# A change to a kernel

A Trainium2 kernel in raw Bass. Each change is traced through the code before it is run; then its result is given, and at the end why.

## The kernel

This version passes the check below. Parts that the changes do not touch are left out, as marked.

~~~python
from contextlib import ExitStack
import numpy as np
import concourse.bass as bass
from concourse import mybir
ALU = mybir.AluOpType
ACT = mybir.ActivationFunctionType
F32 = mybir.dt.float32
F32R = mybir.dt.float32r
BF16 = mybir.dt.bfloat16
I32 = mybir.dt.int32
AX_X = mybir.AxisListType.X
P = 128
BANK = 512
SLAB = 256
EPS = 1e-5
MASKED = -2e38
class SbufPlan:
    def __init__(self, nc, start, end):
        self.nc, self.at, self.end = nc, start, end
    def tile(self, name, shape, dtype=F32):
        size = {F32: 4, F32R: 4, I32: 4, BF16: 2}[dtype]
        for n in shape[1:]:
            size *= n
        t = self.nc.alloc_sbuf_tensor_at(name, list(shape), dtype, offset=self.at)
        self.at += (size + 31) // 32 * 32
        assert self.at <= self.end, (name, self.at, self.end)
        return t
    def pair(self, name, shape):
        return self.tile(name + "_hi", shape, F32R), self.tile(name + "_lo", shape, F32R)
# ... lines 30 to 32 left out
):
    TOK, DM = x.shape
# ... lines 35 to 37 left out
    HD = Wq.shape[1]
    DH = P
    NH = HD // DH
    INTER = gate_idx_T.shape[1]
    NLUT = lut.shape[0]
    NT = TOK // P
    KD = DM // P
    CT = DI // P
    NB = TOK // BANK
    FM = (INTER + P - 1) // P
    FREM = INTER - (FM - 1) * P
    NP = NH // 2
    SCALE = float(1.0 / np.sqrt(np.float32(DH)))
    assert R == P and NT == 8 and KD == 2 and CT == 4 and NB == 2 and NS == 16 and NLUT == 16
    MW = [min(P, INTER - m * P) for m in range(FM)]
    with ExitStack() as ctx:
        sem = lambda name: ctx.enter_context(nc.semaphore(name))
        psum = ctx.enter_context(nc.psum_tensor("psum", [P, 8, BANK], F32))
# ... lines 56 to 58 left out
        ident = keep.tile("ident", [P, P])
# ... lines 60 to 65 left out
        stats = keep.tile("stats", [P, NT, 6])
        mean_var = keep.tile("mean_var", [P, NT, 2])
        var_eps = keep.tile("var_eps", [P, NT])
        rstd = keep.tile("rstd", [P, NT])
# ... lines 70 to 80 left out
        bo_row = keep.tile("bo_row", [P, DM])
        lut_row = keep.tile("lut_row", [P, NLUT])
        lut_step = keep.tile("lut_step", [P, NLUT // 2])
        res = keep.tile("res", [P, NT, DM])
        xn_at = keep.at
        xn = keep.tile("xn", [P, NT, DM])
# ... lines 87 to 139 left out
        wgu = fw.pair("wgu", [P, KD, 2 * INTER])
        wdn = fw.pair("wdn", [P, FM, DM])
# ... lines 142 to 146 left out
        HALF = TOK // 2
        HTOK = TOK // NH
        HH = HALF // HTOK
# ... lines 150 to 153 left out
        neg_max, row_sum, row_inv = (ap_.tile(n, [P, NH, NT]) for n in ("neg_max", "row_sum", "row_inv"))
        ap_.at = max(ap_.at, fp.at)
        w_raw = ap_.tile("w_raw", [P, KD, 2 * DH])
        wk = ap_.pair("wk", [P, KD, 2 * DH])
        wv = ap_.pair("wv", [P, KD, 2 * DH])
        wo = ap_.pair("wo", [P, 2, DM])
        first = ap_.at
        q = [ap_.pair(f"q{i}", [P, TOK]) for i in range(2)]
        pT = ap_.pair("pT", [P, NT, SLAB])
        qstage0 = cursor(first, ap_.at).tile("qstage0", [P, HH, NH, HTOK])
# ... lines 164 to 171 stand in the diff
        wgu_dram = [nc.dram_tensor(f"wgu_dram{i}", [P, KD, 2 * INTER], F32, kind="Internal").ap() for i in range(2)]
        wdn_dram = [nc.dram_tensor(f"wdn_dram{i}", [P, FM, DM], F32, kind="Internal").ap() for i in range(2)]
# ... lines 174 to 181 stand in the diff
        out_stored = sem("out_stored")
        spilled = [sem(f"spilled{i}") for i in range(3)]
        dve_own = sem("dve_own")
        act_own = sem("act_own")
        pool_own = sem("pool_own")
        ln_stats, ln_mv, ln_rstd, ln_xn, ln_turned, ln_hi, ln_lo = (
            sem(n) for n in ("ln_stats", "ln_mv", "ln_rstd", "ln_xn", "ln_turned", "ln_hi", "ln_lo"))
        win_hi, win_x_lo, win_z_lo = sem("win_hi"), sem("win_x_lo"), sem("win_z_lo")
        mw_hi, mw_lo = sem("mw_hi"), sem("mw_lo")
        bits_done, act_picks, pool_picks, weight_picked, weight_hi, weight_lo = (
            sem(n) for n in ("bits_done", "act_picks", "pool_picks", "weight_picked", "weight_hi", "weight_lo"))
        small_done = sem("small_done")
        (xz_made, tap_mid, conv_done, tanh_done, gated, xc_hi, xc_lo, xd_made, xd_hi, xd_lo, dtp_made,
         softp_done, relu_done, dt_done, dtu_done, row_made, row_copied, decay_done, drive_done, scanned,
         weighed, y_added, y_read, inner_f, inner_hi, inner_a_lo, inner_b_lo, op_made, res1) = (
            sem(n) for n in (
# ... lines 198 to 201 left out
        gu_made, f_tanhed, f_gated, f_mult, hid_hi, hid_lo, dn_made, f_res = (
# ... lines 203 to 212 left out
        def product(e, acc, pairs, first=True, last=True):
            n = len(pairs)
            for i, ((wh, wl), (mh, ml)) in enumerate(pairs):
                e.matmul(acc, wh, mh, start=first and i == 0, stop=False)
                e.matmul(acc, wh, ml, start=False, stop=False)
                mm = e.matmul(acc, wl, mh, start=False, stop=last and i == n - 1)
            return mm
        def cut(pair, *ix):
            return tuple(t[ix] for t in pair)
        def split_hi_pool(e, hi, src):
            return e.tensor_scalar(hi, src, 1.0, 0.0, ALU.mult, ALU.add)
        def split_lo(e, lo, src, hi):
            return e.tensor_tensor(lo, src, f32(hi), ALU.subtract)
        builds = []
        for kt in range(KD):
# ... lines 228 to 254 left out
        first_units = [("Q", a, c) for a in range(2) for c in range(NH)]
        first_units += [("K", 0, s) for s in range(NB)] + [("V", 0, t) for t in range(NT // 2)]
        last_units = [("O", NP - 1, t) for t in range(NT // 2)]
        all_units = list(first_units)
        units_at = {}
        for n in range(NH * NT):
            units_at[n] = step_units(n)
            all_units += units_at[n]
        all_units += last_units
        unit_no = {u: k for k, u in enumerate(all_units)}
        hi_no = {u: k for k, u in enumerate(u for u in all_units if u[0] in "KV")}
        wq_chunk = lambda u: u[1] * 4 + u[2] // 4
# ... lines 267 to 274 stand in the diff
            return [(b, min(b + 4, i + 1)) for b in range(0, i + 1, 4)]
        def turned_before(n):
            h, i = divmod(n, NT)
            return 12 * h + (i if i <= 4 else 4 + 2 * (i - 4))
        split_order = [("wk", 0), ("wv", 0)] + [(w, r + (w != "wo")) for r in range(NP) for w in ("wk", "wv", "wo")
                                                if r + (w != "wo") < NP]
        split_no = {k: 2 * n + 2 for n, k in enumerate(split_order)}
        def load_ffn_weights(e, f):
            for i in range(2):
                e.dma_start(f32(wgu[i][:]), wgu_dram[i]).then_inc(ld["wgu"], 16)
            if f == 0:
                e.wait_ge(inner_f, CT)
            for i in range(2):
# ... lines 288 to 304 stand in the diff
            name, r = split_order[n]
            if n >= 1:
                e.wait_ge(w_split, 2 * n)
            cols = slice(r * 2 * DH, (r + 1) * 2 * DH)
            src = Wo[cols, :] if name == "wo" else (Wk if name == "wk" else Wv)[:, cols]
            e.dma_start(w_raw[:], src.rearrange("(k p) n -> p k n", p=P)).then_inc(ld["w"], 16)
        def load_indices(e, b):
            _, _, src, parts, cols = builds[b]
            e.dma_start(idx_t[b % 2][0:parts, 0:cols], src).then_inc(ld[f"idx{b % 2}"], 16)
        @block.sync
        def _(e):
            e.dma_start(res[:], x_t).then_inc(ld["x"], 16)
            e.dma_start(win_raw[:], W_in.rearrange("(k p) n -> p k n", p=P)).then_inc(ld["win"], 16)
            with nc.allow_non_contiguous_dma(reason="small vectors"):
                e.dma_start(lut_row[:], lut.rearrange("(o n) -> o n", o=1).broadcast_to([P, NLUT])).then_inc(ld["lut"], 16)
                load_indices(e, 0)
                e.dma_start(convw[:], conv_w.rearrange("(c p) o k -> p c (o k)", p=P)).then_inc(ld["small"], 16)
                e.dma_start(convb[:], conv_b.rearrange("(c p) -> p c", p=P)).then_inc(ld["small"], 16)
                load_indices(e, 1)
                e.dma_start(wx_raw[:], W_x.rearrange("(c p) n -> p c n", p=P)).then_inc(ld["wx"], 16)
                e.dma_start(wdt_raw[:], W_dt).then_inc(ld["wdt"], 16)
                e.dma_start(wout_raw[:], W_out.rearrange("(c p) n -> p c n", p=P)).then_inc(ld["wout"], 16)
                for t, v in ((bdt, b_dt), (dskip, D)):
                    e.dma_start(t[:], v.rearrange("(c p) -> p c", p=P)).then_inc(ld["scan"], 16)
                e.dma_start(alog[:], A_log.rearrange("(c p) s -> p c s", p=P)).then_inc(ld["scan"], 16)
                for t, v in ((bq_t, bq), (bk_t, bk), (bv_t, bv)):
                    e.dma_start(t[:], v.rearrange("(c p) -> p c", p=P)).then_inc(ld["bias"], 16)
                e.dma_start(bo_row[:], bo.rearrange("(o n) -> o n", o=1).broadcast_to([P, DM])).then_inc(ld["bias"], 16)
            for b in range(2, NBUILD + 3):
# ... lines 334 to 336 left out
                if b >= 3:
                    dram, where, _, parts, cols = builds[b - 3]
                    e.wait_ge(weight_lo, b - 2)
                    for i, t in enumerate(built[b % 3]):
                        e.dma_start(dram[i][where], f32(t[0:parts, 0:cols])).then_inc(spilled[b % 3], 16)
            all_spilled(e)
            e.wait_ge(y_added, 4 * NS)
            load_ffn_weights(e, 0)
            e.wait_ge(op_made, NT)
            load_wq(e, 0)
# ... lines 347 to 360 stand in the diff
                if n % 3 == 0 and 2 * (n // 3) + 1 < NH:
                    load_q(e, 2 * (n // 3) + 1)
                if n % 3 == 2 and 2 * (n // 3) + 2 < NH:
                    load_q(e, 2 * (n // 3) + 2)
            e.wait_ge(q_stored, 32)
            load_ffn_weights(e, 1)
            for i in range(NT):
# ... lines 368 to 384 stand in the diff
                if m in (0, CT):
                    e.wait_ge(win_hi, 1 + m // CT)
                    e.wait_ge(win_z_lo if m else win_x_lo, 1)
                if 3 <= m < 3 + CT:
# ... lines 389 to 391 left out
                for n in range(NB):
                    if m == 0:
                        e.wait_ge(ln_lo, 2 * n + 2)
                    mm = product(e, psum[:, slot(m) + n], [
                        (cut(win, slice(None), k, slice(m * P, (m + 1) * P)),
                         cut(xnT, slice(None), k, slice(n * BANK, (n + 1) * BANK))) for k in range(KD)])
                mm.then_inc(xz_made, 1)
            e.wait_ge(mw_hi, 2)
            e.wait_ge(mw_lo, 2)
            for m, (a, b) in enumerate(((0, R), (R, R + 2 * NS))):
# ... lines 402 to 406 left out
                for n in range(NB):
                    mm = product(e, psum[0:b - a, slot(2 * CT + m) + n], [
# ... lines 409 to 411 left out
            for c in range(CT):
# ... lines 413 to 420 left out
                for n in range(NB):
                    mm = product(e, psum[:, slot(2 * CT + 2 + c) + n], [
# ... lines 423 to 425 left out
            def row(b):
# ... lines 427 to 434 left out
                for n in range(NB):
                    for part in range(2):
                        mm = e.matmul(psum[:, 4 + 2 * w + n],
# ... lines 438 to 440 left out
                mm.then_inc(row_made, 1)
# ... lines 442 to 444 left out
            for j in range(4 * NS):
# ... lines 446 to 449 left out
                for n in range(NB):
                    mm = e.matmul(psum[:, 2 * c + n], ident[:], state[j % 4][:, n * BANK:(n + 1) * BANK],
                                  start=s % NS == 0, stop=s % NS == NS - 1)
                mm.then_inc(y_added, 1)
                if j + 6 < 4 * NS:
                    row(j + 6)
            e.wait_ge(mw_hi, 3)
            e.wait_ge(mw_lo, 3)
            e.wait_ge(inner_a_lo, 2)
            e.wait_ge(inner_b_lo, 2)
# ... lines 460 to 469 stand in the diff
            Q = 2 * FM
            def gate_up(k):
                n, m = divmod(k, FM)
                if k >= 3:
                    e.wait_ge(f_mult, Q * f + k - 2)
                if m == 0:
                    e.wait_ge(ln_lo, 4 * (2 * f + 1) + 2 * n + 2)
                for g in range(2):
                    mm = product(e, psum[0:MW[m], 2 * (k % 3) + g], [
                        (cut(wgu, slice(None), kt, slice(g * INTER + m * P, g * INTER + m * P + MW[m])),
                         cut(xnT, slice(None), kt, slice(n * BANK, (n + 1) * BANK))) for kt in range(KD)])
                mm.then_inc(gu_made, 1)
            def down(i):
                n = i // 4
                e.wait_ge(hid_lo, Q * f + (n + 1) * FM)
                if i >= 2:
                    e.wait_ge(f_res, NT * f + i - 1)
                mm = product(e, psum[:, 6 + i % 2, 0:DM], [
                    (cut(hid[n], slice(0, MW[m]), m, slice((i % 4) * P, (i % 4 + 1) * P)),
                     cut(wdn, slice(0, MW[m]), m, slice(None))) for m in range(FM)])
                mm.then_inc(dn_made, 1)
            e.wait_ge(ld["wgu"], 32 * (f + 1))
            for k in range(FM + 2):
                gate_up(k)
            e.wait_ge(ld["wdn"], 64 * (f + 1))
            for i in range(4):
# ... lines 496 to 502 stand in the diff
                kind, a, b = u
                k = unit_no[u]
                acc = psum[:, unit_bank(k)]
                if bank_free(k):
                    e.wait_ge(unit_done, bank_free(k))
# ... lines 508 to 516 stand in the diff
                    mm = product(e, acc, [
                        (cut(wk, slice(None), kt, slice((a % 2) * P, (a % 2 + 1) * P)),
                         cut(xnT, slice(None), kt, slice(b * BANK, (b + 1) * BANK))) for kt in range(KD)])
                elif kind == "V":
                    e.wait_ge(w_split, split_no[("wv", a)])
                    for t in range(2):
                        mm = product(e, acc[:, t * SLAB:(t + 1) * SLAB], [
                            (cut(xnT, slice(None), kt, slice((2 * b + t) * P, (2 * b + t + 1) * P)),
                             cut(wv, slice(None), kt, slice(None))) for kt in range(KD)])
                else:
                    e.wait_ge(w_split, split_no[("wo", a)])
                    if b == 0:
                        e.wait_ge(oT_lo, 8 * (a + 1))
                    for t in range(2):
                        mm = product(e, acc[:, t * SLAB:(t + 1) * SLAB], [
                            (cut(oT[a % 2], slice(None), hh, slice((2 * b + t) * P, (2 * b + t + 1) * P)),
                             cut(wo, slice(None), hh, slice(None))) for hh in range(2)])
                mm.then_inc(unit_made, 1)
            def scores(n):
# ... lines 536 to 542 left out
                for b in range(0, width, BANK):
# ... lines 544 to 546 left out
                    mm = product(e, acc[:, 0:w], [
                        (cut(q[h % 2], slice(None), slice(i * P, (i + 1) * P)),
                         cut(kT[h % 2], slice(None), slice(b, b + w)))], last=not diagonal)
                    if diagonal:
                        mm = e.matmul(acc[:, w - P:w], ident_b[:], causal_b[:], start=False, stop=True)
                mm.then_inc(scored, 1)
            def turn(n):
                h, i = divmod(n, NT)
                e.wait_ge(normed, n + 1)
                if n == 0:
                    e.wait_ge(unit_done, len(first_units))
                for g, (a, b) in enumerate(groups(i)):
# ... lines 559 to 561 left out
                    for j in range(a, b):
                        mm = e.transpose(psum[:, 4 + t % 2, (j - a) * P:(j - a + 1) * P],
                                         probs[n % 2][:, j * P:(j + 1) * P], ident[:])
                    mm.then_inc(turned, 1)
            def values(n):
# ... lines 567 to 569 left out
                if i == 1:
                    e.wait_ge(unit_done, unit_no[("V", h // 2, NT // 2 - 1)] + 1)
                if s >= 1:
                    e.wait_ge(oT_lo, s)
                acc = psum[:, 6, 0:SLAB]
                vh = lambda j: cut(v2[h // 2 % 2], slice(None), j, slice((h % 2) * DH, (h % 2 + 1) * DH))
# ... lines 576 to 583 stand in the diff
                turn(n)
                if n + 2 < NH * NT:
                    scores(n + 2)
                for u in units_at[n]:
# ... lines 588 to 614 stand in the diff
            def tap(m):
                e.wait_ge(xz_made, m + 1)
                if m >= 2:
                    e.wait_ge(gated, m - 1)
                nc.scalar.activation(taps[m % 2][:], two(m), ACT.Identity, bias=convb_half[:, m:m + 1],
# ... lines 620 to 629 left out
            def xc_high(m):
                e.wait_ge(gated, m + 1)
                nc.scalar.activation(inner[0][:, m], xc[:, m], ACT.Copy).then_inc(xc_hi, 1)
# ... lines 633 to 672 left out
            def row(b):
# ... lines 674 to 677 left out
                dst = (b_row, c_row)[w][s % 3]
# ... lines 679 to 717 left out
        def weight_high(e, b):
# ... lines 719 to 722 left out
            nc.scalar.activation(built[b % 3][0][0:parts, 0:cols], picked[b % 3][0:parts, 0:cols],
                                 ACT.Copy).then_inc(weight_hi, 1)
        def act_ffn(e, f):
            Q = 2 * FM
            for k in range(Q):
                n, m = divmod(k, FM)
                w = MW[m]
                e.wait_ge(gu_made, Q * f + k + 1)
                if k >= 2:
                    e.wait_ge(f_gated, Q * f + k - 1)
                nc.scalar.activation(f_tanh[k % 2][0:w], psum[0:w, 2 * (k % 3)], ACT.Tanh,
# ... lines 734 to 739 stand in the diff
            e.wait_ge(f_mult, 2 * FM * f + k + 1)
            nc.scalar.activation(hid[n][0][0:MW[m], m], f_prod[k % 2][0:MW[m]], ACT.Copy,
                                 scale=0.5).then_inc(hid_hi, 1)
        def unit_target(u, part):
            kind, a, b = u
            if kind == "K":
                return kT[a % 2][part][:, b * BANK:(b + 1) * BANK]
            return v2[a % 2][part][:, 2 * b:2 * b + 2].rearrange("p t c -> p (t c)")
        def act_attention(e):
            def unit(u):
                kind, a, b = u
                if kind not in "KV":
                    return
                k = unit_no[u]
                e.wait_ge(unit_made, k + 1)
                acc = psum[:, unit_bank(k)]
                if kind == "K":
                    nc.scalar.activation(unit_target(u, 0), acc, ACT.Identity,
                                         bias=bk_t[:, a:a + 1]).then_inc(unit_hi, 1)
                else:
                    nc.scalar.activation(unit_target(u, 0), acc, ACT.Copy).then_inc(unit_hi, 1)
# ... lines 761 to 769 left out
            def turned_hi(n):
                h, i = divmod(n, NT)
                for g, (a, b) in enumerate(groups(i)):
                    t = turned_before(n) + g
                    e.wait_ge(turned, t + 1)
                    dst, src = turned_views(n, t, a, b)
                    nc.scalar.activation(dst[0], src, ACT.Copy).then_inc(pT_hi, 1)
            def value_hi(n):
                s = n // 2
                e.wait_ge(pv_made, s + 1)
# ... lines 780 to 790 stand in the diff
                    exp(n + 2)
                for u in units_at[n]:
                    unit(u)
                if n % 2:
                    value_hi(n)
        def turned_views(n, t, a, b):
            c = (n % 2) * P
            dst = [p[:, a:b, c:c + P] for p in pT]
            src = psum[:, 4 + t % 2, 0:(b - a) * P].rearrange("p (j c) -> p j c", c=P)
            return dst, src
        def value_views(s):
            h, g = divmod(s, NT // 2)
            dst = [t[:, h % 2, g * SLAB:(g + 1) * SLAB] for t in oT[h // 2 % 2]]
            return dst, psum[:, 6, 0:SLAB]
        @block.scalar
        def _(e):
            e.wait_ge(ld["win"], 16)
            for cols in (slice(0, DI), slice(DI, 2 * DI)):
                nc.scalar.activation(win[0][:, :, cols], win_raw[:, :, cols], ACT.Copy).then_inc(win_hi, 1)
            act_layer_norm(e, 0)
            e.wait_ge(ld["wx"], 16)
            nc.scalar.activation(wx[0][:], wx_raw[:], ACT.Copy).then_inc(mw_hi, 1)
            e.wait_ge(ld["wdt"], 16)
            nc.scalar.activation(wdt[0][:], wdt_raw[:], ACT.Copy).then_inc(mw_hi, 1)
# ... lines 815 to 840 stand in the diff
            e.wait_ge(ln_hi, 4 * L + g + 1)
            src, dst = turn_views(g)
            nc.vector.tensor_tensor(dst[1], src, f32(dst[0]), ALU.subtract).then_inc(ln_lo, 1)
        def dve_bits(e, b):
            dram, where, src, parts, cols = builds[b]
            a = lambda t: t[0:parts, 0:cols]
            e.wait_ge(ld[f"idx{b % 2}"], 16 * (b // 2 + 1))
# ... lines 848 to 853 left out
        def dve_build(e, b):
            if b + 1 < NBUILD:
                dve_bits(e, b + 1)
            dram, where, src, parts, cols = builds[b]
# ... lines 858 to 869 left out
        def dve_mamba(e):
# ... lines 871 to 881 left out
            def gate(m):
                e.wait_ge(tanh_done, m + 1)
                src = taps[m % 2][:] if m < CT else two(m)
                dst = xc[:, m] if m < CT else sz2[m - CT]
# ... lines 886 to 944 left out
            def silu_gate(c):
                e.wait_ge(y_read, c + 1)
                nc.vector.scalar_tensor_tensor(out=dtu[:, c], in0=dtu[:, c], scalar=0.5, in1=sz2[c],
                                               op0=ALU.mult, op1=ALU.mult).then_inc(inner_f, 1)
# ... lines 949 to 960 left out
                    silu_gate(j - 2 * NS - 2)
            for c in (2, 3):
                skip(c)
                silu_gate(c)
# ... lines 965 to 973 stand in the diff
            def down(i):
                e.wait_ge(dn_made, NT * f + i + 1)
                nc.vector.tensor_tensor(res[:, i], res[:, i], psum[:, 6 + i % 2, 0:DM], ALU.add).then_inc(f_res, 1)
            for k in range(Q):
                n, m = divmod(k, FM)
                w = MW[m]
                e.wait_ge(f_tanhed, Q * f + k + 1)
                if k >= 2:
                    e.wait_ge(f_mult, Q * f + k - 1)
                nc.vector.scalar_tensor_tensor(out=f_gate[k % 2][0:w], in0=f_tanh[k % 2][0:w], scalar=1.0,
                                               in1=psum[0:w, 2 * (k % 3)], op0=ALU.add,
                                               op1=ALU.mult).then_inc(f_gated, 1)
                e.wait_ge(f_gated, Q * f + k + 1)
                if k >= 2:
                    e.wait_ge(hid_lo, Q * f + k - 1)
                nc.vector.tensor_tensor(f_prod[k % 2][0:w], f_gate[k % 2][0:w], psum[0:w, 2 * (k % 3) + 1],
                                        ALU.mult).then_inc(f_mult, 1)
                if k >= 1:
                    hid_low(e, f, k - 1)
# ... lines 993 to 1001 stand in the diff
            e.wait_ge(hid_hi, 2 * FM * f + k + 1)
            nc.vector.scalar_tensor_tensor(out=hid[n][1][0:w, m], in0=f_prod[k % 2][0:w], scalar=0.5,
                                           in1=f32(hid[n][0][0:w, m]), op0=ALU.mult,
                                           op1=ALU.subtract).then_inc(hid_lo, 1)
        def dve_attention(e):
            def unit(u):
                kind, a, b = u
                k = unit_no[u]
                acc = psum[:, unit_bank(k)]
                if kind == "Q":
                    e.wait_ge(unit_made, k + 1)
                    nc.vector.tensor_scalar(qstage[a][:, :, b], acc.rearrange("p (h t) -> p h t", t=HTOK), bq_t[:, b:b + 1], SCALE,
                                            ALU.add, ALU.mult).then_inc(unit_done, 1)
                elif kind == "O":
                    e.wait_ge(unit_made, k + 1)
                    if a == 0:
                        e.wait_ge(bo_added, NT)
                    else:
                        e.wait_ge(unit_done, unit_no[("O", a - 1, b)] + 1)
                    both = res[:, 2 * b:2 * b + 2].rearrange("p t c -> p (t c)")
                    nc.vector.tensor_tensor(both, both, acc, ALU.add).then_inc(unit_done, 1)
                else:
                    e.wait_ge(unit_hi, hi_no[u] + 1)
                    hi = f32(unit_target(u, 0))
                    if kind == "K":
                        nc.vector.scalar_tensor_tensor(out=unit_target(u, 1), in0=acc, scalar=bk_t[:, a:a + 1],
                                                       in1=hi, op0=ALU.add, op1=ALU.subtract).then_inc(unit_done, 1)
                    else:
                        nc.vector.tensor_tensor(unit_target(u, 1), acc, hi, ALU.subtract).then_inc(unit_done, 1)
# ... lines 1031 to 1040 left out
            def turned_lo(n):
                h, i = divmod(n, NT)
                for g, (a, b) in enumerate(groups(i)):
                    t = turned_before(n) + g
                    e.wait_ge(pT_hi, t + 1)
                    dst, src = turned_views(n, t, a, b)
                    nc.vector.tensor_tensor(dst[1], src, f32(dst[0]), ALU.subtract).then_inc(pT_lo, 1)
            def value_lo(n):
                s = n // 2
                e.wait_ge(oT_hi, s + 1)
                dst, src = value_views(s)
# ... lines 1052 to 1061 stand in the diff
                inverse(n)
            for n in range(NH * NT):
                turned_lo(n)
                if n + 2 < NH * NT:
                    row_max(n + 2)
                for u in units_at[n]:
                    unit(u)
                if n + 2 < NH * NT:
# ... lines 1070 to 1077 stand in the diff
            dve_layer_norm(e, 0, lambda i: (ld["x"], 16))
            e.wait_ge(win_hi, 1)
            split_lo(nc.vector, win[1][:, :, 0:DI], win_raw[:, :, 0:DI], win[0][:, :, 0:DI]).then_inc(win_x_lo, 1)
            e.wait_ge(ld["lut"], 16)
            pairs = lut_row[:].rearrange("p (a b) -> p a b", b=2)
            nc.vector.tensor_tensor(lut_step[:], pairs[:, :, 1], pairs[:, :, 0], ALU.subtract).then_inc(small_done, 1)
            dve_bits(e, 0)
            e.wait_ge(ld["small"], 32)
            nc.vector.tensor_scalar(convw_half[:], convw[:], 0.5, None, ALU.mult).then_inc(dve_own, 1)
            own[0] += 1
            nc.vector.tensor_scalar(convb_half[:], convb[:], 0.5, None, ALU.mult).then_inc(small_done, 1)
            e.wait_ge(consts_made, 3)
            nc.vector.tensor_copy(ident_r[:], ident[:]).then_inc(consts_cast, 1)
# ... lines 1091 to 1101 stand in the diff
            for g in range(NT // 2):
                two = slice(2 * g, 2 * g + 2)
                e.wait_ge(ln_mv, NT * L + 2 * g + 2)
                nc.gpsimd.tensor_scalar(var_eps[:, two], mean_var[:, two, 1], 1.0, EPS,
                                        ALU.mult, ALU.add).then_inc(pool_own, 1)
                pown[0] += 1
                e.wait_ge(pool_own, pown[0])
                nc.gpsimd.tensor_tensor(rstd[:, two], var_eps[:, two], half_neg[:, two], ALU.pow).then_inc(ln_rstd, 1)
        pown = [0]
        def pool_lo(e, lo, src, hi, s):
            split_lo(nc.gpsimd, lo, src, hi).then_inc(s, 1)
        def pool_attention(e):
            def split(name, r):
                pair = {"wk": wk, "wv": wv, "wo": wo}[name]
                e.wait_ge(ld["w"], 8 * split_no[(name, r)])
                if r >= 1:
                    last = {"wk": ("K", 2 * r - 1, NB - 1), "wv": ("V", r - 1, NT // 2 - 1),
                            "wo": ("O", r - 1, NT // 2 - 1)}[name]
                    e.wait_ge(unit_made, unit_no[last] + 1)
                split_hi_pool(nc.gpsimd, pair[0][:], w_raw[:]).then_inc(w_split, 1)
# ... lines 1122 to 1137 stand in the diff
                src = q_raw[h % 2][:, :, pc * tok:(pc + 1) * tok].rearrange("p c t -> p t c")
                hi, lo = (t[:, pc * SLAB:(pc + 1) * SLAB].rearrange("p (t c) -> p t c", c=NH) for t in q[h % 2])
                split_hi_pool(nc.gpsimd, hi, src).then_inc(q_hi, 1)
                e.wait_ge(q_hi, npc * h + pc + 1)
                split_lo(nc.gpsimd, lo, src, hi).then_inc(q_split, 1)
            def norm(n):
                h, i = divmod(n, NT)
                e.wait_ge(inv_done, n + 1)
                pr = probs[n % 2][:, 0:(i + 1) * P]
                nc.gpsimd.tensor_scalar(pr, pr, row_inv[:, h, i:i + 1], 0.0, ALU.mult, ALU.add).then_inc(normed, 1)
            split_wq(0)
# ... lines 1149 to 1156 stand in the diff
            norm(0)
            norm(1)
            for n in range(NH * NT):
                h, i = divmod(n, NT)
                r, st = h // 2, (h % 2) * NT + i
                if n + 2 < NH * NT:
                    norm(n + 2)
                if i < TOK // SLAB and h + 1 < NH:
                    q_piece(h + 1, i)
                if st == 4 and r + 1 < NP:
# ... lines 1167 to 1172 left out
        def _(e):
            nc.gpsimd.memset(ident[:], 0.0).then_inc(pool_own, 1)
            nc.gpsimd.memset(causal[:], 0.0).then_inc(pool_own, 1)
            nc.gpsimd.memset(half_neg[:], -0.5).then_inc(consts_made, 1)
# ... lines 1177 to 1185 left out
            for b in range(NBUILD + 2):
# ... lines 1187 to 1196 left out
                if b >= 2:
# ... lines 1198 to 1200 left out
                    src = built[(b - 2) % 3]
# ... lines 1202 to 1256 left out
~~~

## The check

Each version is built for the chip and then run in the instruction-level simulator with its race detector on. The run must end, and the outputs must be finite and agree with the reference within bounds. A version can fail by a data race, a semaphore race, a deadlock, NaN or inf, wrong values, a read of memory that it has not written, or a refusal by the build. The simulator fills memory that was never written with NaN and refuses most reads of bytes that still belong to an earlier tile.

## Change 1, to the kernel above

~~~diff
--- before.py
+++ after.py
@@ -164,8 +164,8 @@
         first = ap_.at
         oT = [ap_.pair(f"oT{i}", [P, 2, TOK]) for i in range(2)]
         wqp = cursor(first, ap_.at)
-        wq_raw = wqp.tile("wq_raw", [P, KD, BANK])
-        wq = [wqp.pair(f"wq{i}", [P, KD, BANK]) for i in range(2)]
+        wq_raw = [wqp.tile(f"wq_raw{i}", [P, KD, BANK]) for i in range(2)]
+        wq = [wqp.pair(f"wq{i}", [P, KD, BANK]) for i in range(3)]
         qstage = [qstage0, cursor(late).tile("qstage1", [P, HH, NH, HTOK])]
         q_raw = [xn[:, i * NT // 2:(i + 1) * NT // 2].rearrange("p t c -> p (t c)").rearrange(
             "p (c t) -> p c t", c=NH) for i in range(2)]
@@ -174,8 +174,10 @@
         q_dram = nc.dram_tensor("q_dram", [NH, P, NH * HTOK], F32, kind="Internal").ap()
         ld = {n: sem("ld_" + n) for n in (
             "x", "win", "small", "scan", "lut", "bias", "wx", "wdt", "wout", "idx0", "idx1",
-            "wgu", "wdn", "w", "wq", "q0", "q1")}
+            "wgu", "wdn", "w", "wq0", "wq1", "q0", "q1")}
         q_stored = sem("q_stored")
+        q_start_stored = sem("q_start_stored")
+        wq_hi = sem("wq_hi")
         consts_made = sem("consts_made")
         ones_made = sem("ones_made")
         consts_cast = sem("consts_cast")
@@ -267,8 +269,10 @@
         def unit_bank(k):
             if k < 2 * NH:
                 return k % 6
-            middle = len(first_units) <= k < len(all_units) - len(last_units)
-            return 7 if middle else 4 + k % 4
+            if k < len(first_units):
+                return 4 + k % 4
+            into_last = k - len(all_units) + len(last_units)
+            return 7 if into_last < 0 else into_last
         def bank_free(k):
             return max((j + 1 for j in range(k) if unit_bank(j) == unit_bank(k)), default=0)
         def groups(i):
@@ -288,17 +292,19 @@
                 e.dma_start(f32(wdn[i][:, 0:FM - 1]), wdn_dram[i][:, 0:FM - 1]).then_inc(ld["wdn"], 16)
                 e.dma_start(f32(wdn[i][0:FREM, FM - 1]), wdn_dram[i][0:FREM, FM - 1]).then_inc(ld["wdn"], 16)
         def load_wq(e, k):
-            if k >= 1:
-                e.wait_ge(wq_split, 2 * k)
-            e.dma_start(wq_raw[:], Wq[:, (k % 4) * BANK:(k % 4 + 1) * BANK].rearrange(
-                "(k p) n -> p k n", p=P)).then_inc(ld["wq"], 16)
-        def store_q(e, half):
+            if k >= 2:
+                e.wait_ge(wq_split, k - 1)
+            e.dma_start(wq_raw[k % 2][:], Wq[:, (k % 4) * BANK:(k % 4 + 1) * BANK].rearrange(
+                "(k p) n -> p k n", p=P)).then_inc(ld[f"wq{k % 2}"], 16)
+        def store_q(e, half, a, b, signal):
             e.wait_ge(unit_done, unit_no[("Q", half, NH - 1)] + 1)
-            e.dma_start(q_dram.rearrange("h p n -> p h n")[:, half * HH:(half + 1) * HH],
-                        qstage[half][:].rearrange("p h c t -> p h (c t)")).then_inc(q_stored, 16)
+            e.dma_start(q_dram.rearrange("h p n -> p h n")[:, half * HH + a:half * HH + b],
+                        qstage[half][:, a:b].rearrange("p h c t -> p h (c t)")).then_inc(signal, 16)
         def load_q(e, h):
-            e.wait_ge(q_stored, 16 * (h // HH + 1))
-            if h >= 2:
+            if h < 2:
+                e.wait_ge(q_start_stored, 16)
+            else:
+                e.wait_ge(q_stored, 16 * (h // HH + 1))
                 e.wait_ge(q_split, 4 * (h - 1))
             e.dma_start(q_raw[h % 2].rearrange("p c t -> p (c t)"), q_dram[h]).then_inc(ld[f"q{h % 2}"], 16)
         def load_w(e, n):
@@ -347,14 +353,14 @@
             load_w(e, 0)
             load_wq(e, 1)
             load_w(e, 1)
-            for k in range(2, 8):
+            for k in range(2, 2 * NH // 4):
                 load_wq(e, k)
-                if k == 6:
-                    store_q(e, 0)
-            load_w(e, 2)
+            store_q(e, 0, 0, 2, q_start_stored)
             load_q(e, 0)
             load_q(e, 1)
-            store_q(e, 1)
+            store_q(e, 0, 2, HH, q_stored)
+            load_w(e, 2)
+            store_q(e, 1, 0, HH, q_stored)
             load_q(e, 2)
             for n in range(3, len(split_order)):
                 load_w(e, n)
@@ -368,17 +374,15 @@
                 e.wait_ge(f_res, NT + i + 1)
                 e.dma_start(out_t[:, i], res[:, i]).then_inc(out_stored, 16)
             e.wait_ge(out_stored, 16 * NT)
-        def pe_layer_norm(e, L):
-            e.wait_ge(consts_made, 2)
-            for g in range(NT // 2):
-                e.wait_ge(ln_xn, NT * L + 2 * g + 2)
-                if g >= 2:
-                    e.wait_ge(ln_lo, 4 * L + g - 1)
-                for t in range(2):
-                    for k in range(KD):
-                        mm = e.transpose(psum[:, 6 + g % 2, (2 * t + k) * P:(2 * t + k + 1) * P],
-                                         xn[:, 2 * g + t, k * P:(k + 1) * P], ident[:])
-                mm.then_inc(ln_turned, 1)
+        def turn_normed(e, L, g):
+            e.wait_ge(ln_xn, NT * L + 2 * g + 2)
+            if g >= 2:
+                e.wait_ge(ln_lo, 4 * L + g - 1)
+            for t in range(2):
+                for k in range(KD):
+                    mm = e.transpose(psum[:, 6 + g % 2, (2 * t + k) * P:(2 * t + k + 1) * P],
+                                     xn[:, 2 * g + t, k * P:(k + 1) * P], ident[:])
+            mm.then_inc(ln_turned, 1)
         def pe_mamba(e):
             slot = lambda n: 2 * (n % 3)
             for m in range(2 * CT):
@@ -460,10 +464,14 @@
             for i in range(NT):
                 if i >= 4:
                     e.wait_ge(res1, i - 3)
-                mm = product(e, psum[:, 4 + i % 4, 0:DM], [
+                mm = product(e, psum[:, i % 4, 0:DM], [
                     (cut(inner, slice(None), c, slice(i * P, (i + 1) * P)), cut(wout, slice(None), c, slice(None)))
                     for c in range(CT)])
                 mm.then_inc(op_made, 1)
+                if i in (4, 6):
+                    turn_normed(e, 1, i // 2 - 2)
+            turn_normed(e, 1, 2)
+            turn_normed(e, 1, 3)
         def dtin_cut(n):
             return tuple(t[:, 0, n * BANK:(n + 1) * BANK] for t in dtin)
         def pe_ffn(e, f):
@@ -496,7 +504,12 @@
                 down(i)
             for k in range(FM + 2, Q):
                 gate_up(k)
+                if f == 0 and k == FM + 3:
+                    turn_normed(e, 2, 0)
+                    turn_normed(e, 2, 1)
             for i in range(4, NT):
+                if f == 0 and i < 6:
+                    e.wait_ge(ln_lo, 8 + i - 3)
                 down(i)
         def pe_attention(e):
             def unit(u):
@@ -508,9 +521,9 @@
                 if kind in "QKV":
                     e.wait_ge(ln_lo, 8 + (2 * a + 2 if kind == "Q" else 4))
                 if kind == "Q":
-                    e.wait_ge(wq_split, 2 * (wq_chunk(u) + 1))
+                    e.wait_ge(wq_split, wq_chunk(u) + 1)
                     mm = product(e, acc, [
-                        (cut(wq[wq_chunk(u) % 2], slice(None), kt, slice((b % 4) * P, (b % 4 + 1) * P)),
+                        (cut(wq[wq_chunk(u) % 3], slice(None), kt, slice((b % 4) * P, (b % 4 + 1) * P)),
                          cut(xnT, slice(None), kt, slice(a * HALF, (a + 1) * HALF))) for kt in range(KD)])
                 elif kind == "K":
                     e.wait_ge(w_split, split_no[("wk", a // 2)])
@@ -576,8 +589,10 @@
                 product(e, acc, [(vh(j), cut(pT, slice(None), j, slice(None))) for j in range(i)], last=False)
                 mm = product(e, acc[:, P:SLAB], [(vh(i), cut(pT, slice(None), i, slice(P, SLAB)))], first=False)
                 mm.then_inc(pv_made, 1)
-            for u in first_units:
+            for k, u in enumerate(first_units):
                 unit(u)
+                if k in (1, 3):
+                    turn_normed(e, 2, 2 + k // 2)
             scores(0)
             scores(1)
             for n in range(NH * NT):
@@ -588,27 +603,32 @@
                     unit(u)
                 if n % 2:
                     values(n)
-            for u in last_units:
+            for t, u in enumerate(last_units):
                 unit(u)
+                if t >= 2:
+                    turn_normed(e, 3, t - 2)
+            turn_normed(e, 3, 2)
+            turn_normed(e, 3, 3)
         @block.tensor
         def _(e):
-            pe_layer_norm(e, 0)
+            e.wait_ge(consts_made, 2)
+            for g in range(NT // 2):
+                turn_normed(e, 0, g)
             pe_mamba(e)
-            pe_layer_norm(e, 1)
             pe_ffn(e, 0)
-            pe_layer_norm(e, 2)
             pe_attention(e)
-            pe_layer_norm(e, 3)
             pe_ffn(e, 1)
         def turn_views(g):
             src = psum[:, 6 + g % 2].rearrange("p (t k c) -> p t k c", t=2, k=KD)
             dst = [t[:, :, g * 2 * P:(g + 1) * 2 * P].rearrange("p k (t c) -> p t k c", t=2) for t in xnT]
             return src, dst
+        def turned_high(e, L, g):
+            e.wait_ge(ln_turned, 4 * L + g + 1)
+            src, dst = turn_views(g)
+            nc.scalar.activation(dst[0], src, ACT.Copy).then_inc(ln_hi, 1)
         def act_layer_norm(e, L):
             for g in range(NT // 2):
-                e.wait_ge(ln_turned, 4 * L + g + 1)
-                src, dst = turn_views(g)
-                nc.scalar.activation(dst[0], src, ACT.Copy).then_inc(ln_hi, 1)
+                turned_high(e, L, g)
         def act_mamba(e):
             slot = lambda n: 2 * (n % 3)
             two = lambda n: psum[:, slot(n):slot(n) + 2].rearrange("p a b -> p (a b)")
@@ -734,6 +754,9 @@
                                      scale=0.5).then_inc(f_tanhed, 1)
                 if k >= 1:
                     hid_high(e, f, k - 1)
+                if f == 0 and k == FM + 3:
+                    turned_high(e, 2, 0)
+                    turned_high(e, 2, 1)
             hid_high(e, f, Q - 1)
         def hid_high(e, f, k):
             n, m = divmod(k, FM)
@@ -780,11 +803,19 @@
                 dst, src = value_views(s)
                 nc.scalar.activation(dst[0], src, ACT.Identity,
                                      bias=bv_t[:, n // NT:n // NT + 1]).then_inc(oT_hi, 1)
+            turned_high(e, 2, 2)
+            turned_high(e, 2, 3)
+            for k in range(3, 2 * NH // 4):
+                e.wait_ge(ld[f"wq{k % 2}"], 16 * (k // 2 + 1))
+                e.wait_ge(wq_split, k)
+                e.wait_ge(unit_made, unit_no[("Q", (k - 3) // 4, 4 * ((k - 3) % 4) + 3)] + 1)
+                nc.scalar.activation(wq[k % 3][0][:], wq_raw[k % 2][:], ACT.Copy).then_inc(wq_hi, 1)
             e.wait_ge(ld["bias"], 64)
             for u in first_units:
                 unit(u)
             exp(0)
             exp(1)
+            e.wait_ge(q_stored, 16)
             for n in range(NH * NT):
                 turned_hi(n)
                 if n + 2 < NH * NT:
@@ -815,26 +846,32 @@
             e.wait_ge(ld["wout"], 16)
             nc.scalar.activation(wout[0][:], wout_raw[:], ACT.Copy).then_inc(mw_hi, 1)
             act_mamba(e)
+            nc.scalar.preload_act_table_set("exp_and_others")
             act_layer_norm(e, 1)
             act_ffn(e, 0)
-            act_layer_norm(e, 2)
             act_attention(e)
             act_layer_norm(e, 3)
             act_ffn(e, 1)
-        def dve_layer_norm(e, L, ready):
+        def ln_statistics(e, L, g, ready):
+            for i in (2 * g, 2 * g + 1):
+                e.wait_ge(*ready(i))
+                nc.vector.bn_stats(stats[:, i], res[:, i]).then_inc(ln_stats, 1)
+            for i in (2 * g, 2 * g + 1):
+                e.wait_ge(ln_stats, NT * L + i + 1)
+                nc.vector.bn_aggr(mean_var[:, i], stats[:, i]).then_inc(ln_mv, 1)
+        def ln_normalise(e, L, g):
+            e.wait_ge(ln_rstd, 4 * L + g + 1)
+            for i in (2 * g, 2 * g + 1):
+                nc.vector.tensor_scalar(xn[:, i], res[:, i], mean_var[:, i, 0:1], rstd[:, i:i + 1],
+                                        ALU.subtract, ALU.mult).then_inc(ln_xn, 1)
+        def dve_layer_norm(e, L, ready, residual=lambda i: None):
             for g in range(NT // 2 + 2):
                 if g < NT // 2:
-                    for i in (2 * g, 2 * g + 1):
-                        e.wait_ge(*ready(i))
-                        nc.vector.bn_stats(stats[:, i], res[:, i]).then_inc(ln_stats, 1)
-                    for i in (2 * g, 2 * g + 1):
-                        e.wait_ge(ln_stats, NT * L + i + 1)
-                        nc.vector.bn_aggr(mean_var[:, i], stats[:, i]).then_inc(ln_mv, 1)
+                    residual(2 * g)
+                    residual(2 * g + 1)
+                    ln_statistics(e, L, g, ready)
                 if 1 <= g <= NT // 2:
-                    e.wait_ge(ln_rstd, 4 * L + g)
-                    for i in (2 * g - 2, 2 * g - 1):
-                        nc.vector.tensor_scalar(xn[:, i], res[:, i], mean_var[:, i, 0:1], rstd[:, i:i + 1],
-                                                ALU.subtract, ALU.mult).then_inc(ln_xn, 1)
+                    ln_normalise(e, L, g - 1)
                 if g >= 2:
                     turned_low(e, L, g - 2)
         def turned_low(e, L, g):
@@ -965,9 +1002,10 @@
             for c in (2, 3):
                 e.wait_ge(inner_hi, c + 1)
                 split_lo(nc.vector, inner[1][:, c], dtu[:, c], inner[0][:, c]).then_inc(inner_b_lo, 1)
-            for i in range(NT):
+            def add_out(i):
                 e.wait_ge(op_made, i + 1)
-                nc.vector.tensor_tensor(res[:, i], res[:, i], psum[:, 4 + i % 4, 0:DM], ALU.add).then_inc(res1, 1)
+                nc.vector.tensor_tensor(res[:, i], res[:, i], psum[:, i % 4, 0:DM], ALU.add).then_inc(res1, 1)
+            dve_layer_norm(e, 1, lambda i: (res1, i + 1), add_out)
         own = [0]
         def dve_ffn(e, f):
             Q = 2 * FM
@@ -993,9 +1031,22 @@
                 if k == FM + 1:
                     for i in range(4):
                         down(i)
+                if f == 0 and k == FM + 2:
+                    for g in range(2):
+                        ln_statistics(e, 2, g, lambda i: (f_res, i + 1))
+                    for g in range(2):
+                        ln_normalise(e, 2, g)
+                if f == 0 and k == FM + 4:
+                    turned_low(e, 2, 0)
+                    turned_low(e, 2, 1)
             hid_low(e, f, Q - 1)
             for i in range(4, NT):
                 down(i)
+                if f == 0 and i % 2:
+                    ln_statistics(e, 2, i // 2, lambda i: (f_res, i + 1))
+            if f == 0:
+                ln_normalise(e, 2, 2)
+                ln_normalise(e, 2, 3)
         def hid_low(e, f, k):
             n, m = divmod(k, FM)
             w = MW[m]
@@ -1052,10 +1103,10 @@
                 nc.vector.scalar_tensor_tensor(out=dst[1], in0=src, scalar=bv_t[:, n // NT:n // NT + 1],
                                                in1=f32(dst[0]), op0=ALU.add, op1=ALU.subtract).then_inc(oT_lo, 1)
             e.wait_ge(ld["bias"], 64)
-            for u in first_units:
+            for k, u in enumerate(first_units):
                 unit(u)
-            for i in range(NT):
-                nc.vector.tensor_tensor(res[:, i], res[:, i], bo_row[:], ALU.add).then_inc(bo_added, 1)
+                if k in (1, 3):
+                    turned_low(e, 2, 2 + k // 2)
             for n in range(2):
                 row_max(n)
             for n in range(2):
@@ -1070,8 +1121,10 @@
                     inverse(n + 2)
                 if n % 2:
                     value_lo(n)
-            for u in last_units:
-                unit(u)
+                if n < NT:
+                    nc.vector.tensor_tensor(res[:, n], res[:, n], bo_row[:], ALU.add).then_inc(bo_added, 1)
+            dve_layer_norm(e, 3, lambda i: (unit_done, unit_no[("O", NP - 1, i // 2)] + 1),
+                           lambda i: None if i % 2 else unit(("O", NP - 1, i // 2)))
         @block.vector
         def _(e):
             nc.vector.memset(ones_col[:], 1.0).then_inc(ones_made, 1)
@@ -1091,11 +1144,8 @@
             nc.vector.tensor_copy(ident_b[:], ident[:]).then_inc(consts_cast, 1)
             nc.vector.tensor_copy(causal_b[:], causal[:]).then_inc(consts_cast, 1)
             dve_mamba(e)
-            dve_layer_norm(e, 1, lambda i: (res1, i + 1))
             dve_ffn(e, 0)
-            dve_layer_norm(e, 2, lambda i: (f_res, i + 1))
             dve_attention(e)
-            dve_layer_norm(e, 3, lambda i: (unit_done, unit_no[("O", NP - 1, i // 2)] + 1))
             dve_ffn(e, 1)
         def pool_layer_norm(e, L):
             e.wait_ge(consts_made, 3)
@@ -1122,16 +1172,18 @@
                 e.wait_ge(w_split, split_no[(name, r)] - 1)
                 split_lo(nc.gpsimd, pair[1][:], w_raw[:], pair[0][:]).then_inc(w_split, 1)
             def split_wq(k):
-                e.wait_ge(ld["wq"], 16 * (k + 1))
-                if k >= 2:
-                    e.wait_ge(unit_made, unit_no[("Q", (k - 2) // 4, 4 * ((k - 2) % 4) + 3)] + 1)
-                split_hi_pool(nc.gpsimd, wq[k % 2][0][:], wq_raw[:]).then_inc(wq_split, 1)
-                e.wait_ge(wq_split, 2 * k + 1)
-                split_lo(nc.gpsimd, wq[k % 2][1][:], wq_raw[:], wq[k % 2][0][:]).then_inc(wq_split, 1)
+                src, (hi, lo) = wq_raw[k % 2], wq[k % 3]
+                e.wait_ge(ld[f"wq{k % 2}"], 16 * (k // 2 + 1))
+                if k < 3:
+                    split_hi_pool(nc.gpsimd, hi[:], src[:]).then_inc(wq_hi, 1)
+                e.wait_ge(wq_hi, k + 1)
+                split_lo(nc.gpsimd, lo[:], src[:], hi[:]).then_inc(wq_split, 1)
             def q_piece(h, pc):
                 npc = TOK // SLAB
                 if h >= 2:
                     e.wait_ge(scored, NT * (h - 1))
+                if h == 1:
+                    e.wait_ge(q_stored, 16)
                 tok = SLAB // NH
                 if pc == 0:
                     e.wait_ge(ld[f"q{h % 2}"], 16 * (h // 2 + 1))
@@ -1149,8 +1201,9 @@
             split("wk", 0)
             split_wq(1)
             split("wv", 0)
+            split_wq(2)
             pool_layer_norm(e, 2)
-            for k in range(2, 8):
+            for k in range(3, 2 * NH // 4):
                 split_wq(k)
             for pc in range(TOK // SLAB):
                 q_piece(0, pc)
~~~

### Trace

1. Hunks in order.
 - SBUF plan: `wq_raw` becomes 2 tiles and `wq` becomes 3 pairs, inside oT's span.
 - Semaphores: `wq0`/`wq1`, `q_start_stored` and `wq_hi` are added.
 - `unit_bank`: the last O units move to PSUM banks 0 to 3.
 - `load_wq`, `store_q`, `load_q`: new waits, partial stores, and a signal parameter.
 - Sync program: store half 0 as [0,2) and [2,HH), then `load_w(2)`, then store half 1, then `load_q(2)`.
 - PE: `turn_normed` replaces `pe_layer_norm` and is interleaved. The output product uses banks 0 to 3.
 - ACT: `turned_high`, `wq` high parts for k 3 to 7, a wait on `q_stored`, a table preload.
 - DVE: layer norm cut into parts, `add_out`, `bo_row` add moved into the head loop, last units inside layer norm 3.
 - Pool: `split_wq` without the later high parts, `q_piece(1)` waits on `q_stored`.

2. SBUF. oT is 4 tiles of 2*TOK*4 = 2*1024*4 = 8192 bytes, 32768 in all. The new contents are `wq_raw` 2*4096 = 8192 and `wq` 3*2*4096 = 24576, together 32768. The cursor ends at `ap_.at`, and the assertion is `self.at <= self.end`, so equality is allowed. The first oT write follows `pv_made`. PE issues values after every Q unit, and each Q unit waited for its low split, so the reads of `wq` and `wq_raw` are over. The region closes.

3. `wq` counts, with 2*NH//4 = 8 from `wq_chunk` and the eight old splits, so NH = 16. Load k=2 waits `wq_split >= 1`, meaning chunk 0's low part is done. Load 7 waits 6, meaning chunk 5, the previous user of `wq_raw[1]`. Each parity semaphore has one load in flight. Pool waits 16*(k//2+1): 16, 16, 32, up to 64 for k=7.
 `wq_hi` is raised by Pool for k<3 and by ACT after. Can the two mix? ACT at k=3 waits `wq_split >= 3`, which follows Pool's three high parts. At k=4 it waits 4, which follows `wq_hi >= 4`. The increments are chained.
 ACT at k=3 rewrites `wq[0]` after `unit_made >= 4`, and at k=7 rewrites `wq[1]` after chunk 4's last unit, number 19, so `unit_made >= 20`. PE does not need ACT's later K/V work for those units. No cycle.

4. Pool order before `pool_layer_norm(e, 2)`: `split_wq(2)` now precedes it. Its load waits only `wq_split >= 1`, and `split("wv", 0)` needs `load_w(1)`, issued earlier after `w_split >= 2`. Nothing there needs layer norm 2, so no deadlock.

5. Layer norm 1. After PE's product i=4, `turn_normed(1,0)` waits `ln_xn >= 10`. DVE reaches it in loop g=1 after residuals 0 to 3, which products 0 to 3 supply. After i=6, `ln_xn >= 12` needs residuals up to 5. Products use banks 0 to 3 and turns use 6 and 7. FFN gate 0 waits `ln_lo >= 6`, reached at g=3 after residuals 6 and 7, so banks 0 to 3 are drained.

6. Layer norm 2 inside FFN 0. DVE at k=FM+2 needs `gu_made` FM+3, which PE supplies before stopping at FM+3. The statistics wait `f_res` 1 to 4, so banks 6 and 7 are read before the turns write them. ACT overwrites `xnT` columns 0:512 while PE's later gates read 512:1024. `down(4)` waits `ln_lo >= 9` and `down(5)` waits 10, draining banks 6 and 7. FM comes from a shape that is not printed; the k == FM+4 branch needs FM at least 5, which the printed lines do not settle. The later turns, after Q units 1 and 3, use banks 6 and 7 while Q units use 0 to 5. Q half 1 waits `ln_lo >= 12`.

7. Last units. Banks 0 to 3 could still hold scores. `turn(127)` waits `normed >= 128`, which follows `inv_done`, so the last row's scores should be consumed; the lines for exp and maximum are left out. `turn_normed(3,0)` writes bank 6 after O unit 0 waited for `oT_lo`, and `turn_normed(3,1)` writes bank 7 after DVE passed the middle units. DVE needs O unit 1 for `ln_xn` 26, already issued. No cycle appears.

8. Staging of q. HTOK is 64 and HH is 8. One head slice of `qstage0` is 16*64*4 = 4096 bytes. Heads 0 and 1 cover 8192 bytes, exactly the `q[0]` pair; heads 2 and 3 cover `q[1]`; heads 4 to 7 cover pT's 16384 bytes. `q_piece(0)` writes `q[0]` after `ld["q0"]`, whose load waited `q_start_stored >= 16`, a semaphore with one store. That part closes. `load_q` into `xn` also follows `unit_done >= 16`, after all layer-2 turns.

9. What does `q_stored >= 16` prove? The increments are:
 `store_q(e, 0, 2, HH, q_stored)` adds 16 on completion;
 `store_q(e, 1, 0, HH, q_stored)` adds 16 on completion.
 Between them is only `load_w(e, 2)`, which waits `w_split >= 4`, and then the second store's `unit_done >= 32`. Does either depend on the first store having landed? `w_split` 4 comes from Pool's early wk and wv splits. `unit_done` 32 comes from DVE writing `qstage[1]`, a different buffer, from PE products. ACT's wait on `q_stored` and Pool's `h == 1` wait come after these. The answer is no.
 Before the change, sync executed `load_q(e, 0)` with `e.wait_ge(q_stored, 16)` between the stores, so only the first store could supply the first 16. That wait now names `q_start_stored`.

10. Both stores can be in flight together. The Trainium skill's DMA page says the 16 engines finish independently, that completion is not FIFO per issuing engine, and that two in-flight DMAs sharing a semaphore can satisfy a threshold with mixed increments. Being on one sync queue does not help. Three waits use the ambiguous value:
 - sync `load_q(2)`: `q_stored >= 16*(2//8+1) = 16`, then reads `q_dram[2]`, written by the first of these stores. Its other wait, `q_split >= 4`, comes from `q_piece(0)`, which needs only `q_start_stored`.
 - Pool `q_piece(1, 0)`: overwrites bytes of `qstage0` heads 2 and 3.
 - ACT before `turned_hi(0)`: guards the overwriting of pT, the bytes of heads 4 to 7.
 All three mean "the half-0 remainder is stored", yet half 1's increments can meet them. Waits for 32, as before `load_ffn_weights(e, 1)`, remain sound.

11. Weighing. Split counts, PSUM turns, the O banks and the space total give no fault in the printed lines, apart from the unprinted FM. The `q_stored` fault lies in program order whatever the timing: two unordered DMA increments and waits at the intermediate value. A data race on `q_dram[2]` or `qstage0` would be its consequence; the ambiguous wait itself is met first. The forecast is a semaphore race on `q_stored`.

Verdict before the run: it fails with a semaphore race (chance of passing: 12 in 100).

### Result

The version failed with a semaphore race.

~~~text
SemaphoreRace: SP (I-332) waits for semaphore $118 q_stored >= 16, which can be met by SP (I-326) (incremented it to 16) and also by SP (I-330) (incremented it to 32): on hardware the wait may pass after either.
~~~

## Trying a fix

Steps 9 and 10 found this fault: I-332 is `load_q(e, 2)` waiting for 16, I-326 the remainder store of half 0, I-330 the half 1 store. Ordering I-330 after I-326's completion on sync repairs this wait and those of ACT and Pool together.

~~~diff
--- before.py
+++ after.py
@@ -361,4 +361,5 @@
             store_q(e, 0, 2, HH, q_stored)
             load_w(e, 2)
+            e.wait_ge(q_stored, 16)
             store_q(e, 1, 0, HH, q_stored)
             load_q(e, 2)
~~~

The second store is issued only after the first has supplied 16, so its increment is ordered after the increments that every wait for 16 counts. The new wait needs only a store already issued, so it adds no cycle, no bytes and no semaphore, and the waits for 32 keep their meaning. What remains is a fault the first one hid, in FM, the last score banks or the turned tiles; the printed lines show none. Chance of passing: 80 in 100.

The patched version passed the check.

The pass confirms the cause as far as the check can; the patched version was not run on a chip. The patch cures the fault: SP issues the half 1 store only after the first 16 has arrived in full. It gives up the overlap of the two stores, while the early start through `q_start_stored` stays. One semaphore per store, with the waits pointed at the right one, would keep that overlap.

## Why change 1 failed

The deciding rule comes from the Trainium skill's DMA page: completion is not FIFO per issuing engine, and two in-flight DMAs sharing a semaphore can fill a threshold early. Before change 1, the wait inside `load_q(e, 0)` stood between the two stores and kept them apart. Without that order a chip could read stale `q_dram[2]`, or overwrite `qstage0` before it is stored; not run.

The trace in hindsight. The forecast of the trace was right. Step 9 decided it, by asking whether anything between the two stores waits for the first to land; step 10 found the three places, the first of which fits the reported SP wait. Only step 10's count falls short as a count of waits executed: `load_q(e, 3)` to `load_q(e, 7)` wait for the same 16, and so do Pool's `q_piece(1, 1)` to `q_piece(1, 3)`. Steps 6 and 7 rested on left-out lines: the value of FM, which must be at least 5 for `k == FM + 4` to be reached, and the scores' consumers. The patched version keeps those lines unchanged, so its pass settles both doubts for the check only.

To carry over. When a change splits a DMA store or moves a wait to a new semaphore, check whether that wait was what kept a second DMA on the old semaphore from being issued before the first had landed. For any remaining wait for an intermediate multiple of 16, an increment that it does not count must be ordered after the wait or after the increments that it counts; otherwise give each store its own semaphore.
